# A change to a kernel

A Trainium2 kernel in Tile. Each change is traced through the code before it is run; then its result is given, and at the end why.

## The inputs

From the reference program:

~~~python
kernel_name = 'mk_conv_attn_hybrid_d2_conv_nhwc128_65abf6'
~~~

The reference program's inputs, by name, type and shape:

~~~text
x: float32 [16, 56, 56, 128]
L0_conv_w_qkv: float32 [128, 384]
L0_conv_pos_emb: float32 [13, 13]
L0_conv_w_out: float32 [128, 128]
L0_conv_b_out: float32 [128]
L1_attn_W: float32 [384, 128]
L1_attn_b: float32 [384]
L1_ffn_W: float32 [128, 128]
L1_ffn_V: float32 [128, 128]
L1_ffn_gamma: float32 [128]
L1_ffn_beta: float32 [128]
~~~

## The kernel

This version passes the check below. Parts that the changes do not touch are left out, as marked.

~~~python
import heapq
import random
from contextlib import ExitStack
import concourse.bass as bass
import concourse.tile as tile
from concourse import mybir
from concourse.masks import make_identity, make_upper_triangular
from concourse._compat import with_exitstack
F32 = mybir.dt.float32
AF = mybir.ActivationFunctionType
ALU = mybir.AluOpType
AX = mybir.AxisListType
WS = 7
DISP = 3
NEG = -1e30
HEADS, HD = 4, 32
U_ORDER = (7, 0, 1, 2, 3, 4, 5, 6)
KB = 7
WARM = 12
TOL2 = 2.0 ** -38
KEYS = ('f', 'a', 'k')
class Buf:
    def __init__(self, tag):
        self.tag = tag
        self.place = None
class Step:
    def __init__(self, engine, cost, rank, emit, after, takes, drops, lag):
        self.engine, self.cost, self.rank, self.emit = engine, cost, rank, emit
        self.takes, self.drops, self.lag = takes, drops, lag
        self.tiles = False
        self.then = []
        self.missing = 0
        for a in after:
            if a is not None:
                a.then.append(self)
                self.missing += 1
class Plan:
    HOP = 0.06
    MARGIN = 0.12
    PASSES = 200
    AHEAD = (30.0, 20.0, 10.0, 5.0)
    SWITCH = 0.1
    NEAR = 3.0
    def __init__(self, bufs):
        self.bufs = dict(bufs)
        self.steps = []
    def step(self, engine, cost, rank, emit, after=(), takes=(), drops=(), lag=None):
        if isinstance(cost, tuple):
            cost, lag = cost
        lag = cost if lag is None else lag
        if engine not in ("PE", "SP"):
            lag += self.MARGIN
        s = Step(engine, cost, rank, emit, after, takes, drops, lag)
        s.n = len(self.steps)
        self.steps.append(s)
        return s
    def run(self, missing, then, rank, gate, begin=None, done=None):
        events, ready, busy, tiles = [], {}, {}, {}
        start = [None] * len(self.steps)
        n = 0
        def push(t, kind, s):
            nonlocal n
            n += 1
            heapq.heappush(events, (t, n, kind, s))
# ... lines 65 to 125 left out
        def begin(s):
            takes = [d for d in s.takes if d not in where]
            tags = [d.tag for d in takes]
            if any(len(left[tag]) < tags.count(tag) for tag in tags):
                return False
            for d in takes:
                where[d], before = left[d.tag].pop(0)
                if before is not None:
                    behind.setdefault(s.n, []).extend(users[before])
            return True
        def done(s):
            for d in s.drops:
                count[d] -= 1
                if not count[d]:
                    left[d.tag].append((where[d], d))
# ... lines 141 to 148 left out
        if any(t is None for t in start):
# ... lines 150 to 164 left out
    def emit(self):
# ... lines 166 to 181 left out
        start, self.span, where, _ = best
        for d, place in where.items():
            d.place = place
        for s in sorted(self.steps, key=lambda s: start[s.n]):
            s.emit()
# ... lines 187 to 206 left out
):
    nc = tc.nc
    B, H, W, C = x.shape
    P = 128
    T = H * W
    NCH = P // 4
    CH = T // NCH
    CK = P
    G = 4
    GT = G * CK
    GROUPS = [(t0, [CK] * G) for t0 in range(0, T - GT + 1, GT)]
    GROUPS.append((T // GT * GT, [T % GT]))
    assert T % GT == CK // 2
    NG = len(GROUPS)
    assert (H + DISP) ** 2 + GT <= 8 * 512 and H % NG == 0 and T % NCH == 0 and CH % KB == 0
    SIDE = H + DISP
    NW = W // WS
    WT = WS * WS
    UT = NW * WT
    NU = H // WS
    const = ctx.enter_context(tc.tile_pool(name="const", bufs=1))
    dram = ctx.enter_context(
        tc.tile_pool(name="dram", bufs=1, space=bass.MemoryType.DRAM)
    )
    NJ = CH // KB
    NQ = B // 4
    NS = 8
    x3_d = dram.tile([B * T, C], F32, name="x3_d")
    xs_d = dram.tile([NJ, P, B - 1, KB, NCH], F32, name="xs_d")
    xn_d = {
        key: dram.tile([B - 1, NG - 1, 4, P, P], F32, name=f"xn{key}_d") for key in KEYS
    }
    hold = ctx.enter_context(tc.tile_pool(name="hold", bufs=1))
    xt_bufs = [hold.tile([P, G * NG, C], F32, name=f"xt_buf{i}") for i in range(3)]
    xw_bufs = [hold.tile([P, NU, 512], F32, name=f"xw_buf{i}") for i in range(2)]
    oT_buf0 = hold.tile([P, NU, 512], F32, name="oT_buf0")
    spare = [hold.tile([P, G * NG, C], F32, name=f"spare{i}") for i in range(2)]
    staged = hold.tile([P, CH, NCH], F32, name="staged")
    def group_tokens(g):
        return GROUPS[g][0], GROUPS[g][0] + sum(GROUPS[g][1])
    def chunks_of(g, xt):
        return xt[: GROUPS[g][1][0], G * g : G * g + len(GROUPS[g][1]), :]
    def whole_chunks(g, xt):
        return xt[:, G * g : G * g + len(GROUPS[g][1]), :]
    def tokens_of(g, image):
        t0, t1 = group_tokens(g)
        return image[t0:t1].rearrange("(k p) c -> p k c", p=GROUPS[g][1][0])
    def load_group(b, xt, g, engine):
        engine.dma_start(
            chunks_of(g, xt), tokens_of(g, x[b].rearrange("h w c -> (h w) c"))
        )
    TB = T // 32
    def block_part(to, q):
        return flat(to)[32 * q : 32 * (q + 1), 0:T].rearrange("p (t c) -> p t c", c=32)
    def load_blocks(b, to, q):
        nc.sync.dma_start(
            block_part(to, q),
            x[b]
            .rearrange("h w c -> (h w) c")
            .rearrange("(t p) c -> p t c", p=32)[:, :, 32 * q : 32 * (q + 1)],
        )
    def load_xs(to, m, first, last):
        nc.sync.dma_start(
            to.rearrange("p n c -> p (n c)").rearrange("p (b f) -> p b f", b=B)[
                :, first:last
            ],
            xs_d[m, :, first:last].rearrange("p b k n -> p b (k n)"),
        )
    def last_xs(to, m):
        part = to.rearrange("p n c -> p (n c)").rearrange(
            "p (b k n) -> p b k n", b=B, k=KB
        )[:, B - 1]
        nc.gpsimd.tensor_copy(part, staged[:, KB * m : KB * (m + 1), :])
    def flat(to):
        dims = " ".join("abc"[: len(to.shape) - 1])
        return to.rearrange(f"p {dims} -> p ({dims})")
    def load_x3(to, m, first, last):
        src = x3_d.rearrange("(g q j) c -> q g (j c)", q=P, j=CH)
        nc.sync.dma_start(
            flat(to)[:, 0 : NQ * KB * C].rearrange("p (g f) -> p g f", g=NQ)[
                :, first:last
            ],
            src[:, first:last, KB * C * m : KB * C * (m + 1)],
        )
    s0 = ExitStack()
    front = s0.enter_context(tc.tile_pool(name="front", bufs=1))
    ident = const.tile([P, P], F32, name="ident")
    make_identity(nc, ident)
    mhalf = const.tile([P, 1], F32, name="mhalf")
    nc.gpsimd.memset(mhalf, -0.5)
    mean_sb = front.tile([P, P], F32, name="mean_sb")
    nc.gpsimd.memset(mean_sb, 1.0 / C)
    pb_sb = front.tile([P, WT], F32, name="pb_sb")
# ... lines 300 to 302 left out
    def constant(name, shape, src, queue=nc.sync, pool=front):
        to = pool.tile(shape, F32, name=name)
        queue.dma_start(to, src)
        return to
    gavg_sb = constant("gavg_sb", [P, P], group_avg)
    wqkv_sb = constant("wqkv_sb", [P, 3 * P], w_qkv)
    wmask_sb = constant("wmask_sb", [P, 2, NW, WT], win_mask)
    nc.sync.dma_start(pb_sb[0:WT, :], pos_bias)
    nc.sync.dma_start(pb_sb[64 : 64 + WT, :], pos_bias)
    wout_sb = constant("wout_sb", [P, P], w_out)
    bout_sb = constant("bout_sb", [P, C], b_out.partition_broadcast(P))
    raw = front.tile([P, GT], F32, name="raw")
# ... lines 315 to 319 left out
    causal_sb = front.tile([P, P], F32, name="causal_sb")
# ... lines 321 to 324 left out
    bqk_neg = front.tile([P, 2], F32, name="bqk_neg")
    bqk_one = front.tile([P, 2], F32, name="bqk_one")
    awc_sb = front.tile([P, 3 * P], F32, name="awc_sb")
    fwTc_sb = front.tile([P, P], F32, name="fwTc_sb")
    bst = const.tile([P, B * NS, 6], F32, name="bst")
    def stir(to, n):
        for _ in range(n):
            nc.tensor.matmul(to, ident, ident, start=True, stop=True)
    with ExitStack() as s1:
        keep = s1.enter_context(tc.tile_pool(name="keep", bufs=1))
        work = s1.enter_context(tc.tile_pool(name="work", bufs=2))
        small = s1.enter_context(tc.tile_pool(name="small", bufs=4))
        def bank(buf, p, *dims):
            n = 1
            for m in dims:
                n *= m
            v = banks[buf.place][:p, 0:n]
            return v.rearrange("p (a b) -> p a b", a=dims[0]) if len(dims) > 1 else v
        owned = {}
        def own(buf, *shape):
            key = buf.tag, buf.place
            if key == ("A", 0):
                return raw.rearrange("p (k c) -> p k c", k=G)
            if key not in owned:
                owned[key] = keep.tile(list(shape), F32, name=f"{buf.tag}_{buf.place}")
            return owned[key]
        AT_SPARE = {"xm": 0, "xp": 3}
        def at_spare(buf):
            k = AT_SPARE[buf.tag] + buf.place
            if k >= NG:
                return flat(xw_bufs[k - NG])[:, NU * 512 - GT :]
            return flat(spare[1])[:, GT * k : GT * (k + 1)]
        NQ2 = 64 + WT
        psum = bass.MemoryType.PSUM
        ps = s1.enter_context(tc.tile_pool(name="ps", bufs=1, space=psum))
        BK = 512
        pairs = [ps.tile([P, 2, BK], F32, name=f"pair{i}") for i in range(2)]
        banks = [ps.tile([P, BK], F32, name=f"bank{i}") for i in range(3)]
        state_bank = ps.tile([P, C + 1], F32, name="state_bank")
        for pair in pairs:
            nc.vector.memset(pair, 0.0)
        p_bufs = []
        for i in range(2):
            pb = keep.tile([P, 2, NW, 64], F32, name=f"p_buf{i}")
            nc.gpsimd.memset(pb[..., WT:], 0.0)
            p_bufs.append(pb)
        x_bufs = []
        for i in range(2):
            if i:
                xb = flat(oT_buf0)[:, NU * 512 - 64 * NW :]
                xb = xb.rearrange("p (w k) -> p w k", w=NW)
            else:
                xb = keep.tile([P, NW, 64], F32, name=f"x_buf{i}")
            nc.gpsimd.memset(xb[..., WT:], 0.0)
            x_bufs.append(xb)
        q_bufs = []
        for i in range(2):
            qb = keep.tile([P, UT], F32, name=f"q_buf{i}")
            q_bufs.append(qb)
        v_bufs = []
        for i in range(2):
            vb = keep.tile([P, G, C + 1], F32, name=f"v_buf{i}")
# ... lines 387 to 391 left out
        plan = Plan(
            {
# ... lines 394 to 404 left out
                "s": 2,
                "pT": 1,
                "xn": 1,
                "xnT": 1,
# ... lines 409 to 417 left out
        SLOT = 13.0
        LEAD = 2.6
        made = {}
        def with_bias():
            wm = wmask_sb.rearrange("p a w k -> p (a w) k")
            nc.vector.tensor_tensor(
                wm, wm, pb_sb.unsqueeze(1).to_broadcast([P, 2 * NW, WT]), ALU.add
            )
        def biases_qk():
            nc.vector.tensor_scalar(bqk_neg, bqk_sb, -1.0, None, ALU.mult)
            nc.vector.tensor_scalar(bqk_one, bqk_sb, 1.0, None, ALU.add)
        def centre(w, to, n, after):
            o, bc = {}, Buf("b")
            def means():
                o["pc"] = bank(bc, P, n)
                nc.tensor.matmul(o["pc"], mean_sb, w, start=True, stop=True)
            def less():
                nc.vector.tensor_tensor(to, w, o["pc"], ALU.subtract)
                nc.vector.tensor_scalar(to, to, float(C) ** 0.5, None, ALU.mult)
            s = plan.step("PE", 0.7, -1.0, means, [after], takes=[bc])
            return plan.step("DVE", 1.2, -1.0, less, [s], drops=[bc, weights])
        weights = Buf("A")
        s = issued = plan.step("SP", 0.1, -1.0, lambda: None, takes=[weights], lag=19.0)
        made["mask"] = plan.step("DVE", 1.6, -1.0, with_bias, [s])
        made["bqk"] = plan.step("DVE", 0.3, 0.5, biases_qk, [s])
        made["awc"] = centre(awT_sb, awc_sb, 3 * P, s)
        made["fwTc"] = centre(fwT_sb, fwTc_sb, P, s)
        def load(b, rank, paced):
            t = {"xt": xt_bufs[b % 3]}
            bufs = [Buf(f"xt{NG * (b % 3) + g}") for g in range(NG)]
            if b == 0:
                first = plan.step("SP", 0.1, rank, lambda: None, takes=bufs)
                parts = []
                for g in range(NG):
                    parts.append(
                        plan.step(
                            "SP", 0.1, rank, lambda: None, [first], lag=4.8 + 0.8 * g
                        )
                    )
                loads[b] = parts
                return t, bufs, parts
            parts = []
            for g in range(NG):
                after = [issued] if b < 3 else [loads[b - 3][g]]
                if b == 2:
                    def touch(g=g):
                        nc.gpsimd.memset(t["xt"][0:1, G * g, 0:1], 0.0)
# ... lines 465 to 469 left out
                def emit(g=g):
                    load_group(b, t["xt"], g, nc.sync)
                parts.append(
                    plan.step(
                        "SP",
# ... lines 475 to 477 left out
                        after,
                        takes=[bufs[g]],
                        lag=6.0 if b < 3 else 5.0,
                    )
                )
            loads[b] = parts
            return t, bufs, parts
        loads = {}
        def load_turned(b, rank):
            buf = Buf("spare")
            parts = []
            for q in range(4):
                parts.append(
                    plan.step(
                        "SP",
                        2.4,
                        rank + q,
                        lambda q=q: load_blocks(b, spare[0], q),
                        [issued, *parts[-1:]],
                        takes=[buf],
                        lag=12.0 if b < 3 else 7.0,
                    )
                )
            return buf, parts
        def transpose_group(pt, xg):
            for cc in range(xg.shape[1]):
                nc.tensor.transpose(
                    pt[:, CK * cc : CK * (cc + 1)], xg[:, cc, :], ident
                )
        def part(g, full, mini):
            return full if g < NG - 1 else mini
        def held_by(steps, t0, t1):
            return steps[t0 // GT : (t1 - 1) // GT + 1]
        def image_rows(xw_buf):
            return flat(xw_bufs[xw_buf.place])[:, 0 : SIDE * SIDE].rearrange(
                "p (y c) -> p y c", y=SIDE
            )
        def turned(b, t, loaded, xw_buf, rank):
# ... lines 516 to 519 left out
            R = H // NG
# ... lines 521 to 524 left out
                def turn_rows(j=j):
                    n = R * W
                    nc.vector.transpose(
                        image_rows(xw_buf)[:, R * j : R * (j + 1), 0:W],
                        flat(spare[0])[:, n * j : n * (j + 1)],
                    )
# ... lines 531 to 542 left out
            for g in range(0 if b else NG):
                bt = Buf("b")
                rk = rank + SLOT * 6.0 * g / NG
                def turn(g=g, bt=bt):
                    t0, t1 = group_tokens(g)
                    xg = whole_chunks(g, t["xt"])
                    pt = bank(bt, P, CK * xg.shape[1])
                    o[g] = pt[:, 0 : t1 - t0]
                    transpose_group(pt, xg)
                def copy(g=g):
                    xw = image_rows(xw_buf)
                    t0, t1 = group_tokens(g)
                    at = t0
                    while at < t1:
                        y, c = divmod(at, W)
                        m = 0 if c else (t1 - at) // W
                        n = m * W if m else min(W - c, t1 - at)
                        src = o[g][:, at - t0 : at - t0 + n]
                        if m:
                            src = src.rearrange("p (y c) -> p y c", y=m)
                            nc.scalar.copy(xw[:, y : y + m, 0:W], src)
                        else:
                            nc.scalar.copy(xw[:, y, c : c + n], src)
                        at += n
                pe = plan.step(
                    "PE",
                    part(g, (0.44, 0.60), (0.11, 0.28)),
                    rk,
                    turn,
                    [loaded[g]],
                    takes=[bt, xw_buf],
                )
                cp = plan.step(
                    "ACT",
                    part(g, (0.58, 0.71), (0.15, 0.28)),
                    rk,
                    copy,
                    [pe],
                    drops=[bt],
# ... lines 582 to 584 left out
            for j in range(NG):
                def stat(j=j):
                    if o["st"] is None:
                        o["st"] = small.tile(
                            [P, NG, 6], F32, tag="gst", name=f"gst_{b}", bufs=2
                        )
                    rows = image_rows(xw_buf)[:, R * j : R * (j + 1), 0:W]
                    nc.vector.bn_stats(o["st"][:, j, :], rows)
# ... lines 593 to 604 left out
            def again():
                xw = image_rows(xw_buf)
                nc.gpsimd.tensor_copy(xw[:, 0:H, W:SIDE], xw[:, 0:H, 0:DISP])
                nc.gpsimd.tensor_copy(xw[:, H:SIDE, :], xw[:, 0:DISP, :])
            def mean():
                o["mv"] = small.tile([P, 2], F32, tag="mv", name=f"mv_{b}", bufs=2)
                nc.vector.bn_aggr(o["mv"], o["st"].rearrange("p g s -> p (g s)"))
            def group_mean():
                if b == 0:
                    stir(state_bank[:, 0:P], 6)
                o["pg"] = bank(bg, P, 1)
                nc.tensor.matmul(o["pg"], gavg_sb, o["mv"][:, 0:1], start=True, stop=True)
            def spread():
                o["gm"] = small.tile([P, 1], F32, tag="gm", name=f"gm_{b}", bufs=2)
                nc.vector.tensor_scalar(o["gm"], o["pg"], -1.0, None, ALU.mult)
                d = small.tile([P, 1], F32, tag="gd", name=f"gd_{b}", bufs=2)
                nc.vector.tensor_scalar(d, o["pg"], o["mv"][:, 0:1], None, ALU.subtract)
                o["q"] = small.tile([P, 1], F32, tag="gq", name=f"gq_{b}", bufs=2)
                nc.vector.tensor_scalar(
                    o["q"], d, d, o["mv"][:, 1:2], ALU.mult, ALU.add
                )
            def group_var():
                if b == 0:
                    stir(state_bank[:, 0:P], 3)
                o["pv"] = bank(bv, P, 1)
                nc.tensor.matmul(o["pv"], gavg_sb, o["q"], start=True, stop=True)
            def eps():
                o["ve"] = small.tile([P, 1], F32, tag="gve", name=f"gve_{b}", bufs=2)
                nc.vector.tensor_scalar(o["ve"], o["pv"], 1e-5, None, ALU.add)
            def root():
                o["rs"] = small.tile([P, 1], F32, tag="grs", name=f"grs_{b}", bufs=2)
                nc.gpsimd.tensor_tensor(o["rs"], o["ve"], mhalf, ALU.pow)
            def shift():
                if b == 0:
                    stir(state_bank[:, 0:P], 6)
                o["nb"] = small.tile([P, 1], F32, tag="gnb", name=f"gnb_{b}", bufs=2)
                nc.gpsimd.tensor_tensor(o["nb"], o["gm"], o["rs"], ALU.mult)
            s = plan.step("DVE", (0.26, 0.35), rk, mean, stats)
            s = plan.step("PE", (0.15, 0.29), rk, group_mean, [s], takes=[bg])
            s = plan.step("DVE", (0.49, 0.57), rk, spread, [s], drops=[bg])
            s = plan.step("PE", (0.16, 0.32), rk, group_var, [s], takes=[bv])
            s = plan.step("DVE", (0.06, 0.15), rk, eps, [s], drops=[bv])
            s = plan.step("POOL", (0.52, 0.55), rk, root, [s])
# ... lines 648 to 650 left out
        def row_parts(u):
            y0 = WS * u + DISP
            if y0 + WS <= H:
                return ((0, y0, WS),)
            return ((0, y0, H - y0), (H - y0, 0, WS - (H - y0)))
        last_turn = [None, None]
        last_score = [None, None]
        last_value = [None, None]
        def window_row(b, u, i, o, t, taken, normed, xw_buf, oT_buf, rank):
            n = f"{b}_{u}"
            d = {}
            bq, bk, bv = Buf("b"), Buf("b"), Buf("b")
            kT, v, s, pT = Buf("kT"), Buf("v"), Buf("s"), Buf("pT")
            asc, apt, apa = Buf("a"), Buf("a"), Buf("a")
            qT = q_bufs[i % 2]
            pr = p_bufs[i % 2]
            nb = 2 * NW
            def gather_windows():
                y = DISP + WS * u
                d["xk"] = x_bufs[i % 2]
                nc.scalar.activation(
                    d["xk"][:, :, 0:WT].rearrange("p w (i j) -> p w i j", i=WS),
                    image_rows(xw_buf)[:, y : y + WS, DISP:SIDE].rearrange(
                        "p i (w j) -> p w i j", w=NW
                    ),
                    AF.Identity,
                    bias=o["nb"],
                    scale=o["rs"],
                )
            def proj(j, key, buf):
                xk = d["xk"][:, :, 0:WT]
                d[key] = bank(buf, P, NW, WT)
                nc.tensor.matmul(
                    d[key], wqkv_sb[:, j * P : (j + 1) * P], xk, start=True, stop=True
                )
            def q_out():
                nc.scalar.activation(
                    qT,
                    d["pq"].rearrange("p w k -> p (w k)"),
                    AF.Copy,
                    scale=HD**-0.5,
                )
            def k_out():
                d["kT"] = own(kT, P, UT)
                nc.scalar.copy(d["kT"], d["pk"].rearrange("p w k -> p (w k)"))
            def values():
                d["pv"] = bank(bv, P, NW // 2, P)
                for w2 in range(NW // 2):
                    nc.tensor.matmul(
                        d["pv"][:, w2, :],
                        d["xk"][:, 2 * w2 : 2 * w2 + 2, :].rearrange(
                            "p w k -> p (w k)"
                        ),
                        wqkv_sb[:, 2 * P : 3 * P],
                        start=True,
                        stop=True,
                    )
            def v_out():
                d["v"] = own(v, P, NW // 2, P)
                nc.scalar.copy(d["v"], d["pv"])
            def scores():
                sc = pairs[asc.place]
                d["sc"] = sc
                for w in range(NW):
                    for hh in range(2):
                        for hp in range(2):
                            r = HD * (2 * hp + hh)
                            nc.tensor.matmul(
                                sc[64 * hh : 64 * hh + WT, hp, w * WT : (w + 1) * WT],
                                qT[r : r + HD, w * WT : (w + 1) * WT],
                                d["kT"][r : r + HD, w * WT : (w + 1) * WT],
                                start=True,
                                stop=True,
                            )
            def masked():
                d["s"] = own(s, P, 2, NW, WT)
                mask = wmask_sb[:, 1 if u == NU - 1 else 0]
                nc.vector.tensor_tensor(
                    d["s"].rearrange("p h w k -> p h (w k)"),
                    d["sc"][:, :, 0:UT],
                    mask.rearrange("p w k -> p (w k)")
                    .unsqueeze(1)
                    .to_broadcast([P, 2, UT]),
                    ALU.add,
                )
                d["sf"] = d["s"].rearrange("p h w k -> p (h w) k")
            def maxima():
                d["mx"] = small.tile([P, nb], F32, tag="mx", name=f"mx_{n}")
                nc.vector.tensor_reduce(d["mx"], d["sf"], AX.X, ALU.max)
            def minus():
                nc.gpsimd.tensor_tensor(
                    d["sf"],
                    d["sf"],
                    d["mx"].unsqueeze(2).to_broadcast([P, nb, WT]),
                    ALU.subtract,
                )
            prf = pr.rearrange("p h w k -> p (h w) k")[:, :, 0:WT]
            def expo():
                nc.scalar.activation(prf, d["sf"], AF.Exp)
            def sums():
                d["sm"] = small.tile([P, nb], F32, tag="sm", name=f"sm_{n}")
                nc.vector.tensor_reduce(d["sm"], prf, AX.X, ALU.add)
                d["rc"] = small.tile([P, nb], F32, tag="rc", name=f"rc_{n}")
                nc.vector.reciprocal(d["rc"], d["sm"])
            def scaled():
                nc.gpsimd.tensor_tensor(
                    prf, prf, d["rc"].unsqueeze(2).to_broadcast([P, nb, WT]), ALU.mult
                )
            def turn():
                pt = pairs[apt.place].rearrange("p h (w q) -> p h w q", w=NW // 2)
                d["pt"] = pt
                for hp in range(2):
                    for w2 in range(NW // 2):
                        nc.tensor.transpose(
                            pt[:, hp, w2, 0:NQ2],
                            pr[0:NQ2, hp, 2 * w2 : 2 * w2 + 2, :].rearrange(
                                "p w k -> p (w k)"
                            ),
                            ident[0:NQ2, 0:NQ2],
                        )
            def turn_out():
                d["pT"] = own(pT, P, 2, NW // 2, P)
                nc.scalar.copy(d["pT"][..., 0:NQ2], d["pt"][..., 0:NQ2])
            def mix():
                pa = pairs[apa.place]
                d["pa"] = pa
                for w2 in range(NW // 2):
                    for h in range(HEADS):
                        for par in range(2):
                            a = 64 * par
                            nc.tensor.matmul(
                                pa[HD * h : HD * (h + 1), par, w2 * WT : (w2 + 1) * WT],
                                d["v"][a : a + WT, w2, HD * h : HD * (h + 1)],
                                d["pT"][
                                    a : a + WT, h // 2, w2, 64 * (h % 2) : 64 * (h % 2) + WT
                                ],
                                start=True,
                                stop=True,
                            )
            def mix_out():
                if "oT" not in t:
                    t["oT"] = flat(oT_buf0)
                rows = t["oT"][:, DISP : DISP + T].rearrange(
                    "p (y w q j) -> p q w y j", y=H, w=NW // 2, q=2
                )
                first = t["oT"][:, 0:T].rearrange("p (y c) -> p y c", y=H)
                last = NW // 2 - 1
                for par in range(2):
                    src = d["pa"][:, par, 0 : UT // 2].rearrange(
                        "p (w i j) -> p w i j", w=NW // 2, i=WS
                    )
                    for i0, y0, m in row_parts(u):
                        at, ys = slice(i0, i0 + m), slice(y0, y0 + m)
                        pieces = [(rows[:, 0, :, ys], src[:, :, at])]
# ... lines 805 to 811 left out
                        for to, piece in pieces:
                            nc.scalar.copy(to, piece)
            st = plan.step
            xk = st("ACT", (0.48, 0.59), rank, gather_windows, [*taken, *normed, last_value[i % 2]], drops=[xw_buf])
            pq = st("PE", (0.67, 0.83), rank, lambda: proj(0, "pq", bq), [xk, last_score[i % 2]], takes=[bq])
            q = st("ACT", (0.48, 0.59), rank, q_out, [pq], drops=[bq])
            pk = st("PE", (0.67, 0.83), rank, lambda: proj(1, "pk", bk), [pq], takes=[bk])
            k = st("ACT", (0.48, 0.59), rank, k_out, [pk], takes=[kT], drops=[bk])
            pv = st("PE", (0.89, 1.06), rank, values, [pk], takes=[bv])
            last_value[i % 2] = pv
            vo = st("ACT", (0.48, 0.59), rank, v_out, [pv], takes=[v], drops=[bv])
            sc = st("PE", (0.88, 0.95), rank, scores, [q, k, last_turn[i % 2]], takes=[asc], drops=[kT])
            last_score[i % 2] = sc
            m = st("DVE", (0.88, 0.97), rank, masked, [sc, None if b else made["mask"]], takes=[s], drops=[asc])
            m = st("DVE", (0.87, 0.96), rank, maxima, [m])
            m = st("POOL", (1.47, 1.51), rank, minus, [m])
            e = st("ACT", (0.77, 0.88), rank, expo, [m], drops=[s])
            m = st("DVE", (1.17, 1.26), rank, sums, [e])
            m = st("POOL", (1.48, 1.52), rank, scaled, [m])
            tu = st("PE", (0.77, 0.94), rank, turn, [m], takes=[apt])
            last_turn[i % 2] = tu
            tu = st("ACT", (0.81, 0.92), rank, turn_out, [tu], takes=[pT], drops=[apt])
            mi = st("PE", (0.74, 0.81), rank, mix, [tu, vo], takes=[apa], drops=[pT, v])
            sc.tiles = mi.tiles = True
            cost = (0.91, 1.04) if u < NU - 1 else (1.47, 1.65)
            return st("ACT", cost, rank, mix_out, [mi], takes=[oT_buf], drops=[apa])
        last_pd = [[], []]
        chain = {"state": None, "kept": None, "buf": None, "project": None, "a": None, "f": None, "k": None}
        def blocks_moved(key, b, g):
            return key in KEYS and b < B - 1 and g < NG - 1
        def through_dram(key, b, g, src, xp, rank, after, drops):
            there = xn_d[key][b, g]
            runs = there.rearrange("s (q i) r -> i (s q) r", q=4)
            def away():
                nc.sync.dma_start(
                    there.rearrange("s p r -> p s r"),
                    src().rearrange("p (s r) -> p s r", s=4),
                )
            def back():
                for s4 in range(4):
                    to = at_spare(xp)[32 * s4 : 32 * (s4 + 1)]
                    if key == "k":
                        to = to.rearrange("i (n c) -> i n c", c=32)
                        part = runs[:, :, 32 * s4 : 32 * (s4 + 1)]
                    else:
                        to = to.rearrange("i (q r) -> i q r", q=4)
                        part = there[s4].rearrange("(q i) r -> i q r", q=4)
                    nc.sync.dma_start(to, part)
            s = plan.step("SP", 0.7, rank, away, after, drops=drops, lag=5.5)
            return plan.step("SP", 1.6, rank, back, [s], takes=[xp], lag=5.5 + (0.5 if key == "k" else 0.0))
        def layer_scale(t, g, d, key, rank, after, to, drops=()):
# ... lines 863 to 867 left out
            def stats():
                st6 = small.tile([P, G, 6], F32, tag="lst", name=f"lst_{n}")
                d["st"] = st6[:np, :nk]
                for cc in range(nk):
                    nc.vector.bn_stats(d["st"][:, cc, :], xg[:, cc, :])
            def join():
                s6 = d["st"].rearrange("p c s -> p s c")
                dm = small.tile([P, G], F32, tag="ld", name=f"ld_{n}")[:np, :nk]
                v = small.tile([P, G], F32, tag="lv", name=f"lv_{n}")[:np, :nk]
# ... lines 877 to 881 left out
                rs = small.tile([P, G], F32, tag="lrs", name=f"lrs_{n}")
# ... lines 883 to 886 left out
            def scale():
                if blocks:
# ... lines 889 to 895 left out
                    return
                d["xn"] = own(xn, P, G, C)[:, :nk]
                (nc.vector if end else nc.gpsimd).tensor_tensor(
                    d["xn"][:np],
# ... lines 900 to 902 left out
                )
            def turn():
                if end:
                    stir(state_bank[:, 0:P], 7 if nk > 1 else 3)
                pt = bank(bt, P, nk * CK)
                d["pt"] = pt[:, 0 : nk * np]
                transpose_group(pt, d["xn"])
            def out():
                d["xT"] = own(to, P, GT)
                nc.scalar.copy(d["xT"][:, : nk * np], d["pt"])
            def turn_blocks():
                d["xT"] = own(to, P, GT)
                nc.vector.transpose(
                    d["xT"].rearrange("p (k s i) -> p k s i", k=G, s=4),
                    at_spare(xp).rearrange("p (q k c) -> p k q c", q=4, k=G),
                )
# ... lines 919 to 921 left out
            cost = part(g, (1.01, 1.05), (0.36, 0.40))
            sc = plan.step(
                "DVE" if end else "POOL",
                part(g, (0.68, 0.77), (0.20, 0.28)) if end else cost,
# ... lines 926 to 931 left out
            if blocks:
                s = through_dram(key, t["b"], g, lambda: d["xm"], xp, rank, [sc], [xn])
                s = plan.step(
                    "DVE",
# ... lines 936 to 942 left out
                chain[key] = s
                return s, sc
            s = plan.step(
                "PE",
                part(g, (0.44, 0.60), (0.11, 0.28)),
                rank,
                turn,
                [sc],
                takes=[bt],
                drops=[xn],
# ... lines 953 to 962 left out
            chain[key] = s
            return s, sc
        def store(b, g, t, done, xt_buf, rank):
            def emit():
                nc.sync.dma_start(
                    tokens_of(g, x3_d[T * b : T * (b + 1)]), chunks_of(g, t["xt"])
                )
# ... lines 970 to 980 left out
        def token_group(b, g, i, t, turned_x, rows_done, oT_buf, xt_buf, rank):
# ... lines 982 to 989 left out
            def plus_bias():
                nc.gpsimd.tensor_tensor(
                    xg,
                    xg,
                    bout_sb[:np].unsqueeze(1).to_broadcast([np, nk, C]),
                    ALU.add,
                )
            def project():
                po = bank(bo, P, nk, C)
                d["po"] = po[:np]
                for cc in range(nk):
                    nc.tensor.matmul(
                        po[:, cc, :],
                        t["oT"][:, t0 + CK * cc : t0 + CK * (cc + 1)],
                        wout_sb,
                        start=True,
                        stop=True,
                    )
            def plus_attention():
                nc.vector.tensor_tensor(xg, d["po"], xg, ALU.add)
            bo = Buf("b")
            s0 = st("POOL", part(g, (1.23, 1.27), (0.40, 0.45)), rank - SLOT, plus_bias, [turned_x, None if b else issued])
            s1 = st(
                "PE",
                part(g, (0.89, 1.05), (0.22, 0.38)),
                rank,
# ... lines 1016 to 1024 left out
            def feature(j):
                key = f"f{j}"
                bp, r, f = Buf("b"), Buf("r"), Buf(key)
                def proj():
                    d[f"p{j}"] = bank(bp, P, nt)
                    nc.tensor.matmul(
                        d[f"p{j}"],
                        awc_sb[:, j * P : (j + 1) * P],
                        d["xT"][:, :nt],
                        start=True,
                        stop=True,
                    )
                def relu():
                    d[f"r{j}"] = own(r, P, GT)[:, :nt]
                    nc.scalar.activation(
                        d[f"r{j}"],
                        d[f"p{j}"],
                        AF.Relu,
                        bias=bqk_neg[:, j : j + 1],
                        scale=-1.0,
                    )
                def expo():
                    nc.scalar.activation(d[f"r{j}"], d[f"r{j}"], AF.Exp, scale=-1.0)
                def larger():
                    d[key] = own(f, P, GT)
                    nc.vector.scalar_tensor_tensor(
                        d[key][:, :nt],
                        d[f"p{j}"],
                        bqk_one[:, j : j + 1],
                        d[f"r{j}"],
                        ALU.add,
                        ALU.max,
                    )
                p = st("PE", part(g, (0.86, 1.02), (0.17, 0.33)), rank, proj, [xo, *first], takes=[bp], drops=[xnT])
                s = st("ACT", part(g, (0.58, 0.69), (0.22, 0.31)), rank, relu, [p], takes=[r])
                s = st("ACT", part(g, (0.53, 0.63), (0.16, 0.26)), rank, expo, [s])
# ... lines 1061 to 1064 left out
            def chunk(f, cc):
                return f[:, CK * cc : CK * (cc + 1)]
            def values():
                pv = bank(bv, P, nk, C)
                d["pv"] = pv[:np]
                for cc in range(nk):
                    nc.tensor.matmul(
                        pv[:, cc, :],
                        chunk(d["xT"], cc),
                        awc_sb[:, 2 * P : 3 * P],
                        start=True,
                        stop=True,
                    )
            def v_out():
                nc.vector.tensor_tensor(
                    v1[:np, :nk, 0:C],
                    d["pv"],
                    bv_sb[:np].unsqueeze(1).to_broadcast([np, nk, C]),
                    ALU.add,
                )
# ... lines 1085 to 1087 left out
            def turn_k():
                d["pk"] = bank(bk, P, nk, C)
                for cc in range(nk):
                    nc.tensor.transpose(d["pk"][:, cc, :], chunk(d["f1"], cc), ident)
            def k_out():
                d["k"] = own(k, P, G, C)
                nc.scalar.copy(d["k"], d["pk"])
            def turn_blocks():
                d["k"] = own(k, P, G, C)
                nc.vector.transpose(d["k"].rearrange("p k c -> p (k c)"), at_spare(xp))
# ... lines 1098 to 1114 left out
            def products():
                d["pA"] = bank(bA, P, nk, np)
                for cc in range(nk):
                    nc.tensor.matmul(
                        d["pA"][:, cc, :],
                        chunk(d["f1"], cc),
                        chunk(d["f0"], cc)[:, :np],
                        start=True,
                        stop=True,
                    )
            def A_out():
                d["A"] = own(A, P, G, CK)[:, :nk]
                nc.vector.tensor_tensor(
                    d["A"][:, :, :np],
                    d["pA"],
                    causal_sb[:, :np].unsqueeze(1).to_broadcast([P, nk, np]),
                    ALU.mult,
                )
# ... lines 1133 to 1135 left out
            def attend(cc):
                c = G * g + cc
                if cc == 0:
                    d["pn"] = pairs[apn.place]
                to = d["pn"][:, cc // 2, (C + 1) * (cc % 2) : (C + 1) * (cc % 2 + 1)]
                if c > 0:
                    nc.tensor.matmul(
                        to, chunk(d["f0"], cc), t["states"][c], start=True, stop=False
                    )
                nc.tensor.matmul(
                    to, d["A"][:, cc, :], v1[:, cc, :], start=c == 0, stop=True
                )
            def gather(cc):
                c = G * g + cc
                if c == 0:
                    t["pd"] = state_bank
                nc.tensor.matmul(
                    t["pd"],
                    d["k"][:, cc, :],
                    v1[:, cc, :],
                    start=c == 0,
                    stop=True,
                    skip_group_check=True,
                )
            def copy_state(cc, buf):
                c = G * g + cc
                state = own(buf, P, C + 1)
                nc.scalar.copy(state, t["pd"])
                t.setdefault("states", {})[c + 1] = state
# ... lines 1165 to 1201 left out
            def divisors():
                na, ni = max(nk // 2, 1), min(nk, 2)
                pn4 = d["pn"][:np, 0:na, 0 : ni * (C + 1)].rearrange(
                    "p a (i c) -> p a i c", i=ni
                )
                d["pn4"] = pn4
                den = small.tile([P, 2, 2], F32, tag="den", name=f"den_{n}")
                den = den[:np, 0:na, 0:ni]
                nc.vector.tensor_scalar(den, pn4[:, :, :, C], 1e-6, None, ALU.add)
                rd = small.tile([P, 2, 2], F32, tag="rd", name=f"rd_{n}")
                d["rd"] = rd[:np, 0:na, 0:ni]
                nc.vector.reciprocal(d["rd"], den)
            def update():
                for cc in range(nk):
                    nc.vector.scalar_tensor_tensor(
                        xg[:, cc, :],
                        d["pn4"][:, cc // 2, cc % 2, 0:C],
                        d["rd"][:, cc // 2, cc % 2 : cc % 2 + 1],
                        xg[:, cc, :],
                        ALU.mult,
                        ALU.add,
                    )
# ... lines 1224 to 1229 left out
            def whole():
                d["pw"] = bank(bw, P, nt)
                nc.tensor.matmul(d["pw"], fwTc_sb, df["xT"][:, :nt], start=True, stop=True)
# ... lines 1233 to 1259 left out
        def store_inputs(b, t, done, rank):
            def emit():
                nc.sync.dma_start(
                    xs_d[:, :, b].rearrange("m p k n -> p m (k n)"),
                    t["xsT"].rearrange("p (m k) n -> p m (k n)", k=KB),
                )
            return plan.step(
                "SP", 4.0, rank, emit, done, drops=[t["xs_buf"]], lag=8.0
            )
        bss = []
        most = (B - 1) / B
        bma = const.tile([P, 2], F32, name="bma")
        def most_stats():
            n = (B - 1) * NS
            nc.vector.bn_aggr(bma, bst[:, 0:n].rearrange("p g s -> p (g s)"))
            nc.vector.tensor_scalar(
                bma[:, 1:2], bma[:, 1:2], most, 1e-5, ALU.mult, ALU.add
            )
        stored, xs_stored, turns = {}, [], None
        for b in range(B):
# ... lines 1280 to 1308 left out
            R = NCH // NS
            for j in range(NS):
                def batch_stats(b=b, j=j, t=t):
                    nc.vector.bn_stats(
                        bst[:, b * NS + j, :], t["xsT"][:, :, R * j : R * (j + 1)]
                    )
# ... lines 1315 to 1331 left out
        def fetch(kind, m, first, last, after, tag=None):
            def emit():
                if tag is not None and tag[:2] == "xt":
                    ahead[kind][m] = xt_bufs[int(tag[2:])]
                elif tag in ("spare0", "spare1"):
                    ahead[kind][m] = spare[int(tag[5:])]
                elif tag is not None:
                    ahead[kind][m] = {
                        "xw": xw_bufs,
                        "oT": [oT_buf0],
                    }[tag][takes[0].place]
                (load_xs if kind == "xs" else load_x3)(ahead[kind][m], m, first, last)
# ... lines 1344 to 1354 left out
        def x3_until(b):
            return [s for c in range(b) for s in stored[c]]
        def xs_until(b):
            return xs_stored[:b]
# ... lines 1359 to 1364 left out
        before = [s for b in range(B - 3, B) for s in loads[b]]
# ... lines 1366 to 1378 left out
        def sigmoid_table():
            nc.scalar.activation(early, mhalf, AF.Sigmoid)
        early = const.tile([P, 1], F32, name="early")
# ... lines 1382 to 1384 left out
        bmb = const.tile([P, 2], F32, name="bmb")
        nc.vector.bn_aggr(bmb, bst[:, (B - 1) * NS :].rearrange("p g s -> p (g s)"))
        bd = const.tile([P, 1], F32, name="bd")
        nc.vector.tensor_tensor(bd, bmb[:, 0:1], bma[:, 0:1], ALU.subtract)
        bvar = const.tile([P, 1], F32, name="bvar")
# ... lines 1390 to 1392 left out
        bq = const.tile([P, 1], F32, name="bq")
        nc.vector.scalar_tensor_tensor(bq, bd, most / B, bd, ALU.mult, ALU.mult)
        bsc = const.tile([P, 1], F32, name="bsc")
        nc.vector.tensor_tensor(bsc, bq, bvar, ALU.add)
        nc.gpsimd.tensor_tensor(bsc, bsc, mhalf, ALU.pow)
        bmean = const.tile([P, 1], F32, name="bmean")
# ... lines 1399 to 1402 left out
        bsh = const.tile([P, 1], F32, name="bsh")
# ... lines 1404 to 1406 left out
    SEG = NCH
    GB = B // 2
# ... lines 1409 to 1412 left out
    with ExitStack() as s2:
        rin = s2.enter_context(tc.tile_pool(name="rin", bufs=1))
        ryo = s2.enter_context(tc.tile_pool(name="ryo", bufs=2))
        y0 = rin.tile([P, B, SEG], F32, name="y0")
        yend = rin.tile([P, B, SEG], F32, name="yend")
        nc.gpsimd.memset(y0, 0.0)
        psum = bass.MemoryType.PSUM
        ps_s = s2.enter_context(tc.tile_pool(name="ps_s", bufs=1, space=psum))
        ps_o = s2.enter_context(tc.tile_pool(name="ps_o", bufs=2, space=psum))
        z_bufs = [
            ps_s.tile([P, 2, GB, SEG], F32, name=f"z_buf{i}") for i in range(6)
# ... lines 1424 to 1435 left out
        stir(ps_o.tile([P, P], F32, tag="o", name="stirred"), 12)
# ... lines 1437 to 1441 left out
        xs_ring += [rin.tile([P, G * NG, C], F32, name=f"xs_ring{i}") for i in range(2)]
        x3_ring = [ahead["x3"][m] for m in range(3)]
        x3_ring += [rin.tile([P, NQ, KB, C], F32, name=f"x3_ring{i}") for i in range(2)]
        NX, N3 = len(xs_ring), len(x3_ring)
        def xs_of(m):
            to = ahead["xs"][m] if m >= NJ - 2 else xs_ring[m % NX]
            return to.rearrange("p n c -> p (n c)").rearrange(
                "p (b k n) -> p b k n", b=B, k=KB
            )
        def x3_of(m):
            to = flat(x3_ring[m % N3])[:, 0 : NQ * KB * C]
            return to.rearrange("p (g k c) -> p g k c", g=NQ, k=KB)
# ... lines 1454 to 1468 left out
        def step(z, y_prev, y):
            if y_prev is not None:
                nc.tensor.matmul(
                    z, fvT_sb, y_prev, start=False, stop=True, skip_group_check=True
                )
            nc.scalar.activation(y, z, AF.Sigmoid, bias=bsh)
        def segments(n, prev):
# ... lines 1476 to 1483 left out
            def load_inputs(m):
                if m not in ahead["xs"] or n != "a" and m < NJ - 2:
                    load_xs(xs_ring[m % NX], m, 0, B - 1)
                    last_xs(xs_ring[m % NX], m)
            def load_layer(m):
                first = NQ - 1 if n == "a" and m in ahead["x3"] else 0
                load_x3(x3_ring[m % N3], m, first, NQ)
            blocks = {}
            def turned_half(at, h):
                m, k = at
                y = blocks[at]
                if h == 0:
                    blocks["po"] = ps_o.tile([P, NQ, C], F32, tag="o", name=f"pot_{n}{m}_{k}")
                for q in range(NQ // 2 * h, NQ // 2 * (h + 1)):
                    nc.tensor.transpose(
                        blocks["po"][:, q, :],
                        y[:, 4 * q : 4 * (q + 1), :].rearrange("p b s -> p (b s)"),
                        ident,
                    )
# ... lines 1503 to 1526 left out
            for p, (j, ns, slot, warming) in enumerate(pairs):
                y = ryo.tile([P, 2, B, SEG], F32, tag="y", name=f"y_{n}_{p}")
# ... lines 1529 to 1563 left out
        d = ryo.tile([P, 2, B, SEG], F32, tag="y", name="seam")[:, 0, :, 0 : SEG - 1]
# ... lines 1565 to 1569 left out
        cnt = rin.tile([P, 1], F32, name="seam_count")
        nc.vector.tensor_reduce(cnt, d, AX.XY, ALU.add)
        ones = rin.tile([P, 1], F32, name="ones")
        nc.vector.memset(ones, 1.0)
        pc = ps_o.tile([1, 1], F32, tag="o", name="pc")
        nc.tensor.matmul(pc, cnt, ones, start=True, stop=True)
        bad = rin.tile([1, 1], mybir.dt.int32, name="bad")
# ... lines 1577 to 1626 left out
def _program(arrays):
    import concourse.bacc as bacc
    nc = bacc.Bacc("TRN2", target_bir_lowering=False, num_devices=1)
    args = [
        nc.dram_tensor(n, a.shape, mybir.dt.from_np(a.dtype), kind="ExternalInput").ap()
        for n, a in arrays.items()
    ]
    shape = arrays["in_x_dram"].shape
    args.append(nc.dram_tensor("out_0_dram", shape, F32, kind="ExternalOutput").ap())
    with tile.TileContext(nc) as tc:
        tile_conv_attn_hybrid(tc, *args)
    return nc
def kernel(**inputs):
    from concourse.bass_utils import run_bass_kernel_spmd as run
    arrays = _arrays(inputs)
    r = run(_program(arrays), [arrays], core_ids=[0])
    return r.results[0]["out_0_dram"]
~~~

## The check

Each version is built for the chip and then run in the instruction-level simulator with its race detector on. The run must end, and the outputs must be finite and agree with the reference within bounds. A version can fail by a data race, a semaphore race, a deadlock, NaN or inf, wrong values, a read of memory that it has not written, or a refusal by the build. The simulator fills memory that was never written with NaN and refuses most reads of bytes that still belong to an earlier tile. Tile gives a tile its slot at its first write; tiles of one tag take their slots in the order in which the code first writes them, while other ready work may be reordered; a deadlock over slots is found when the kernel is built.

## Change 1, to the kernel above

~~~diff
--- before.py
+++ after.py
@@ -354,7 +354,6 @@
             if k >= NG:
                 return flat(xw_bufs[k - NG])[:, NU * 512 - GT :]
             return flat(spare[1])[:, GT * k : GT * (k + 1)]
-        NQ2 = 64 + WT
         psum = bass.MemoryType.PSUM
         ps = s1.enter_context(tc.tile_pool(name="ps", bufs=1, space=psum))
         BK = 512
@@ -493,7 +492,7 @@
                         2.4,
                         rank + q,
                         lambda q=q: load_blocks(b, spare[0], q),
-                        [issued, *parts[-1:]],
+                        [issued, *(parts[-1:] if b > 1 else [])],
                         takes=[buf],
                         lag=12.0 if b < 3 else 7.0,
                     )
@@ -757,20 +756,22 @@
                     prf, prf, d["rc"].unsqueeze(2).to_broadcast([P, nb, WT]), ALU.mult
                 )
             def turn():
-                pt = pairs[apt.place].rearrange("p h (w q) -> p h w q", w=NW // 2)
+                pt = pairs[apt.place][..., 0:UT].rearrange("p i (n q) -> p i n q", q=WT)
                 d["pt"] = pt
                 for hp in range(2):
                     for w2 in range(NW // 2):
-                        nc.tensor.transpose(
-                            pt[:, hp, w2, 0:NQ2],
-                            pr[0:NQ2, hp, 2 * w2 : 2 * w2 + 2, :].rearrange(
-                                "p w k -> p (w k)"
-                            ),
-                            ident[0:NQ2, 0:NQ2],
-                        )
+                        for hh in range(2):
+                            q = 64 * hh
+                            nc.tensor.transpose(
+                                pt[:, hh, NW // 2 * hp + w2, :],
+                                pr[q : q + WT, hp, 2 * w2 : 2 * w2 + 2, :].rearrange(
+                                    "p w k -> p (w k)"
+                                ),
+                                ident[q : q + WT, q : q + WT],
+                            )
             def turn_out():
-                d["pT"] = own(pT, P, 2, NW // 2, P)
-                nc.scalar.copy(d["pT"][..., 0:NQ2], d["pt"][..., 0:NQ2])
+                d["pT"] = own(pT, P, 2, NW, WT)
+                nc.scalar.copy(d["pT"], d["pt"])
             def mix():
                 pa = pairs[apa.place]
                 d["pa"] = pa
@@ -781,9 +782,7 @@
                             nc.tensor.matmul(
                                 pa[HD * h : HD * (h + 1), par, w2 * WT : (w2 + 1) * WT],
                                 d["v"][a : a + WT, w2, HD * h : HD * (h + 1)],
-                                d["pT"][
-                                    a : a + WT, h // 2, w2, 64 * (h % 2) : 64 * (h % 2) + WT
-                                ],
+                                d["pT"][a : a + WT, h % 2, NW // 2 * (h // 2) + w2, :],
                                 start=True,
                                 stop=True,
                             )
@@ -828,11 +827,11 @@
             e = st("ACT", (0.77, 0.88), rank, expo, [m], drops=[s])
             m = st("DVE", (1.17, 1.26), rank, sums, [e])
             m = st("POOL", (1.48, 1.52), rank, scaled, [m])
-            tu = st("PE", (0.77, 0.94), rank, turn, [m], takes=[apt])
-            last_turn[i % 2] = tu
-            tu = st("ACT", (0.81, 0.92), rank, turn_out, [tu], takes=[pT], drops=[apt])
+            tu = st("PE", (0.40, 0.50), rank, turn, [m], takes=[apt])
+            last_turn[i % 2] = tp = tu
+            tu = st("ACT", (0.72, 0.83), rank, turn_out, [tu], takes=[pT], drops=[apt])
             mi = st("PE", (0.74, 0.81), rank, mix, [tu, vo], takes=[apa], drops=[pT, v])
-            sc.tiles = mi.tiles = True
+            sc.tiles = mi.tiles = tp.tiles = True
             cost = (0.91, 1.04) if u < NU - 1 else (1.47, 1.65)
             return st("ACT", cost, rank, mix_out, [mi], takes=[oT_buf], drops=[apa])
         last_pd = [[], []]
~~~

### Trace

1. The hunks in order.
- Hunk 1 removes `NQ2 = 64 + WT`; its uses were in `turn` and `turn_out`.
- Hunk 2: in `load_turned`, for b ≤ 1 the four `load_blocks` steps no longer follow one another in the plan; touches `spare[0]`, Buf "spare".
- Hunk 3: `turn` views `pairs[apt.place]` as `[P, 2, n, WT]` and issues one transpose per (hp, w2, hh) from `pr[q : q + WT]`, q = 0 or 64; `turn_out` gives `pT` the shape `[P, 2, NW, WT]` and copies all of `pt`.
- Hunk 4: `mix` reads `d["pT"][a : a + WT, h % 2, NW // 2 * (h // 2) + w2, :]`.
- Hunk 5: plan costs of `turn` and `turn_out` change, and the `turn` step gets `tiles = True`.

2. Sizes. WT = 49. `T % GT == CK // 2` gives T mod 512 = 64, and `(H + DISP) ** 2 + GT <= 4096` gives H ≤ 56. H = W = 56 gives T = 3136 = 6·512 + 64, so NW = 8, UT = 392, NU = 8, NG = 7. `U_ORDER` has eight entries, which agrees. NQ2 was 113. No printed line outside the two rewritten functions uses `NQ2`; the left-out lines are not shown.

3. The new view. `pairs[i]` is `[P, 2, 512]` fp32, two banks. `[..., 0:UT]` keeps 392 columns per bank, split as n = 392/49 = 8. The index `NW // 2 * hp + w2` runs 0..3 for hp = 0 and 4..7 for hp = 1. The first transpose (hp 0, w2 0, hh 0) writes bank 0, columns 0..48; the second writes bank 1, columns 0..48. A middle one (hp 1, w2 1, hh 0) has n = 5, columns 245..293. The last (hp 1, w2 3, hh 1) writes bank 1, columns 343..391, ending at byte 1568 of 2048. Every output stays in one bank and the 16 outputs cover `pt` exactly, so `turn_out` reads only columns just written, on all 128 partitions.

4. Operand shapes. The input `pr[q : q + WT, hp, 2 * w2 : 2 * w2 + 2, :]` is 49 partitions by 2·64 = 128 contiguous columns, since `pb` is `[P, 2, NW, 64]`. Its transpose is 128 by 49, matching `pt[:, hh, n, :]`. `ident[q : q + WT, q : q + WT]` is a diagonal block, a 49×49 identity, on the same partitions as the data. Start partitions are 0 and 64, both among the positions the Trainium skill ("TensorE: Matmul & The Clock Gate") allows, with the output starting at 0. The output starts at multiples of 196 bytes, 4-byte aligned, in fp32, so the pairing rule for narrow transposes does not apply. `scores` already writes 49-column fp32 pieces at the same offsets, and here dtype and alignment are met directly.

5. Row tiles and banks inside `turn`. With 49 contraction rows at 0 and 64, consecutive transposes are different row tiles and may run together. The Trainium skill ("PSUM — Partial Sum Buffer") states that different row tiles must not write one bank at the same time. The index `pt[:, hh, ...]` with `q = 64 * hh` sends rows 0..48 always to bank 0 and rows 64..112 always to bank 1. Each bank therefore sees one row tile. `mix` has the same structure: `a = 64 * par` writes `pa[..., par, ...]`.

6. Neighbours on PE. Could another step's matmul from a different row tile write the same pair close to `turn`? The pair's previous user is `scores`, `turn` or `mix`, and each is read afterwards by another engine (`masked` on DVE, `turn_out` or `mix_out` on ACT), the step that drops the "a" Buf. Reads cover both banks: `d["sc"][:, :, 0:UT]`, `d["pt"]`, `d["pa"][:, par, ...]`. `turn` must wait for that read, and the read waited for the earlier writes. The same holds after: the next writer waits for `turn_out`, which waits for all 16 transposes. For `attend`, `divisors` and `update` read the pair; in the short last group only bank 0 is written and read. Steps on `banks` use other tiles. The `tiles` flag is set as for `scores` and `mix`; its use in `run` is left out.

7. Written-bits. Sixteen transposes share two banks, eight each. Nothing accumulates onto another's output; the columns are disjoint. The earlier version packed four per bank through the same `nc.tensor.transpose` call, and a clear of bits leaves data in place, so earlier outputs survive until `turn_out`.

8. Who writes the bytes read. `expo` writes `prf` on all 128 partitions, columns 0..48 of each 64; columns 49..63 come from `nc.gpsimd.memset(pb[..., WT:], 0.0)`. The new reads take partitions 0..48 and 64..112, a subset of the former 0..112. Output partitions 49..63 and 113..127 of `pt` carry the zero padding, finite, and `mix` never reads them.

9. Does leaving columns unwritten matter for other readers of the pair? `masked` reads partitions 49..63 and 113..127 of `d["sc"]`, which `scores` does not write. They hold the initial `nc.vector.memset(pair, 0.0)` or finite leftovers. The new `turn` leaves zeros there in columns 0..391. Those rows then pass through mask, max, exp and a sum of at least 1 where the mask rows are finite, and they are no longer read by `turn` at all, so the change lessens exposure.

10. Head mapping. `scores` uses `r = HD * (2 * hp + hh)`, so head h has hp = h // 2, hh = h % 2, with queries on partitions `64 * hh`. New `pT[p, hh, 4·hp + w2, j]` holds `pr[64·hh + j, hp, 2·w2 + p // 64, p % 64]`. `mix` reads partitions `64·par .. 64·par + 48`, index `h % 2`, index `4·(h // 2) + w2`: keys of window 2·w2 + par against the 49 queries of head h. For h = 3, w2 = 2, par = 1: hh = 1, n = 6, window 5, and `d["v"][64:113, 2, 96:128]` is window 5's values of head 3. This equals the old read at columns `64 * (h % 2)`.

11. Space. `pT` shrinks from 2·4·128·4 = 4096 to 2·8·49·4 = 3136 bytes per partition. `own` caches by tag and place, and `turn_out` is the only printed taker of "pT", writing the whole tile.

12. Hunk 2. All four parts have `takes=[buf]`. In `begin`, `takes = [d for d in s.takes if d not in where]`, so the first part to start takes the place and the rest take nothing and proceed. Each writes its own partitions `32 * q : 32 * (q + 1)` of `spare[0]`. Only the taker gets a `behind` entry; does another part get emitted ahead of an earlier user's reads? For b = 1 (b = 0 is turned on PE, `range(0 if b else NG)`) the place has no earlier user unless b = 0 also calls `load_turned`; the call site is left out. Even then no part begins until `left["spare"]` is refilled by `done`, that is after the previous droppers finish in plan time. Readers in `turn_rows` take their dependencies in left-out lines; `parts` is still returned whole. If they waited only on the last part, q = 3 has the latest rank `rank + q` on the one SP queue, so it would likely start last.

13. Changed costs move emission order by `start[s.n]` and can change the place that each Buf gets in `begin`; this hunk leaves the `after` edges, `last_turn[i % 2]` and takes/drops intact, and emission order still follows them.

14. Weighing. No printed line shows a fault: shapes, coverage and head mapping agree. The riskiest new access is the pair of row-tiled transposes into one PSUM tile, closed by `pt[:, hh, ...]` with `q = 64 * hh`. Residual risks are a builder refusal of a transpose starting at partition 64, a bank conflict between row tiles under a new schedule, or a left-out use. The forecast is a pass.

Verdict before the run: it passes the check (chance of passing: 77 in 100).

### Result

The version passed the check.

## Why change 1 passed

A near version failed with a data race:

~~~text
PsumBankConflict: PSUM bank conflict (core 0): PE WRITE(pair0_145) and the earlier PE WRITE(pair0_145) both use PSUM bank 1, partitions 0-31, and nothing orders them: the earlier instruction is PE instruction #134 and engine PE is only synchronized with PE instructions through #123. PSUM collision: two Tensor Engine matmuls from different row tiles (stationary operands at SBUF partitions 64 and 0, tiling mode 64x128) write the same PSUM bank quadrant (partitions 0-127 and 0-127) without ordering. The PE array runs different row tiles of one tiling mode concurrently; on trn2 this is NRT error 1004 (PSUM_COLLISION) at 4 or more fp32 columns per matmul and silently wrong sums at 1-2 columns.
[cut]
~~~

From that version to this one (the hunks that bear on the fault; 3 others are left out):

~~~diff
--- before.py
+++ after.py
@@ -758,13 +757,13 @@
                 )
             def turn():
-                pt = pairs[apt.place].rearrange("p h (w q) -> p h w q", w=NW // 2)
+                pt = pairs[apt.place][..., 0:UT].rearrange("p i (n q) -> p i n q", q=WT)
                 d["pt"] = pt
-                for w2 in range(NW // 2):
-                    for hp in range(2):
+                for hp in range(2):
+                    for w2 in range(NW // 2):
                         for hh in range(2):
-                            q, bank2 = 64 * hh, (hp + hh) % 2
+                            q = 64 * hh
                             nc.tensor.transpose(
-                                pt[:, bank2, w2, q : q + WT],
-                                pr[q : q + WT, bank2, 2 * w2 : 2 * w2 + 2, :].rearrange(
+                                pt[:, hh, NW // 2 * hp + w2, :],
+                                pr[q : q + WT, hp, 2 * w2 : 2 * w2 + 2, :].rearrange(
                                     "p w k -> p (w k)"
                                 ),
~~~

The place that could most easily break is `turn`. Its 16 transposes alternate between SBUF partitions 0 and 64 (`q = 64 * hh`), which are two row tiles. The Trainium skill ("PSUM — Partial Sum Buffer") states that different row tiles must not write one bank at the same time, and the message states the rule per bank quadrant; each transpose here writes partitions 0-127, so all four quadrants of its bank.

The line that holds is the output `pt[:, hh, NW // 2 * hp + w2, :]`. The bank index is `hh`, so start 0 always writes the pair's first bank and start 64 its second. The eight pieces of 49 columns fill 392 of 512 per bank.

The near version chose `bank2 = (hp + hh) % 2`. For one `w2` the order is (hp, hh) = (0,0), (0,1), (1,0), (1,1), giving banks 0, 1, 1, 0 from starts 0, 64, 0, 64. The second and third transposes both write bank 1 from starts 64 and 0. This matches the message: `pair0_145`, bank 1, "stationary operands at SBUF partitions 64 and 0". The pair is likely these two; the message numbers only the earlier of the two, #134.

At 49 fp32 columns, the message gives error 1004 on trn2 (not run).

The trace in hindsight. The forecast was right. Step 5 decided it: bank index `hh` tied to `q = 64 * hh`, and the near version's conflict shows that this was the real risk. Step 2 inferred H = W = 56 from the asserts. Step 6 noted the left-out use of `tiles` in `run`, but did not rest on it. Step 12 rested on the left-out call of `load_turned` and the dependencies of `turn_rows`. Step 7 leaned partly on the earlier version's packing. The pass settles, for the build and simulator, that a transpose starting at partition 64 is accepted, that no left-out line needed `NQ2`, and that the new schedule raised no bank conflict.

To carry over. When a change splits a PE transpose or matmul into pieces whose operands start at different SBUF partitions (0 and 64), list the PSUM bank and output partitions of each piece in issue order and check that, among pieces of one tiling mode, each bank quadrant is written from one start partition only, unless a wait or an explicit drain orders the writes.
